# A change to a kernel

A Trainium2 kernel in Tile for eight cores. Each change is traced through the code before it is run; then its result is given, and at the end why.

## The inputs

From the reference program:

~~~python
kernel_name = 'mk_decoder_postln_d1_seqx_r4_24ba00'
~~~

The reference program's inputs, by name, type and shape, before any split over the cores:

~~~text
x: bfloat16 [8, 256, 256]
ctx_1024: bfloat16 [8, 256, 256]
L0_attn_W_kv: bfloat16 [256, 64]
L0_attn_g_kv: bfloat16 [64]
L0_attn_W_kdec: bfloat16 [64, 256]
L0_attn_W_vdec: bfloat16 [64, 256]
L0_attn_W_q: bfloat16 [256, 128]
L0_attn_W_qdec: bfloat16 [128, 256]
L0_attn_W_krope: bfloat16 [256, 512]
L0_attn_W_qrope: bfloat16 [128, 512]
L0_attn_W_o: bfloat16 [256, 256]
L0_xattn_W: bfloat16 [256, 256]
L0_xattn_b: bfloat16 [256]
L0_ffn_Wg: bfloat16 [256, 8]
L0_ffn_bg: bfloat16 [8]
L0_ffn_W1: bfloat16 [8, 256, 1024]
L0_ffn_b1: bfloat16 [8, 1024]
L0_ffn_W2: bfloat16 [8, 1024, 256]
L0_ffn_b2: bfloat16 [8, 256]
~~~

## The kernel

This version passes the check below.

~~~python
import numpy as np
import ml_dtypes
import concourse.bass as bass
import concourse.tile as tile
from concourse import mybir
BF = mybir.dt.bfloat16
F32 = mybir.dt.float32
F16 = mybir.dt.float16
I32 = mybir.dt.int32
U32 = mybir.dt.uint32
AF = mybir.ActivationFunctionType
OP = mybir.AluOpType
AX = mybir.AxisListType
ET = mybir.EngineType
CORES = ("core_a", "core_b", "hbm")
def input_shard_spec():
    return {"x": (CORES, None, None), "ctx_1024": (CORES, None, None)}
def _tables():
    inv = 1.0 / 10000.0 ** (np.arange(0, 32, 2, dtype=np.float32) / 32)
    fr = np.outer(np.arange(256, dtype=np.float32), inv)
    cos = np.cos(np.concatenate([fr, fr], -1)).T
    sin = np.sin(np.concatenate([fr, fr], -1)).T.copy()
    sin[:16] *= -1
    cos, sin = np.tile(cos, (4, 1)), np.tile(sin, (4, 1))
    rope = np.concatenate([cos, sin], 1).reshape(128, 2, 2, 128).transpose(0, 2, 1, 3).reshape(128, 512)
    par = (np.arange(128) // 16) % 2
    msk = np.stack([1 - par, par], 1).astype(np.float32)
    return [m.astype(ml_dtypes.bfloat16) for m in (rope, msk)]
def kernel(tc, ins, outs):
    nc = tc.nc
    PE, ACT, DVE, POOL, SP = nc.tensor, nc.scalar, nc.vector, nc.gpsimd, nc.sync
    ctx_ = []
    def open_(g):
        p = g.__enter__()
        ctx_.append(g)
        return p
    sb = open_(tc.sbuf_pool(name="sb", bufs=1))
    wk = open_(tc.sbuf_pool(name="wk", bufs=3))
    pb = open_(tc.psum_pool(name="pb", bufs=2))
    po = open_(tc.psum_pool(name="po", bufs=3))
    pj = open_(tc.psum_pool(name="pj", bufs=1))
    def big(dt=F32):
        return pb.tile([128, 2, 512] if dt == F32 else [128, 2, 1024], dt, tag="big", name="big")
    def small(dt=F32):
        return po.tile([128, 512] if dt == F32 else [128, 1024], dt, tag="small", name="small")
    c_rope, c_misc = [nc.inline_tensor(m, name="ctab%d" % i) for i, m in enumerate(_tables())]
    def load(eng, name, shape, src):
        t = sb.tile(shape, BF, name=name)
        eng.dma_start(out=t[:], in_=src)
        return t
    def kp(w):
        return ins[w].rearrange("(k p) n -> p k n", p=128)
    sched = tc.manual_schedule()
    sched.__enter__()
    ACT.preload_act_table_set("natural_log_exp_and_others")
    wz = sb.tile([128, 512], BF, name="wz")
    DVE.memset(wz[:], 0.0)
    onest = sb.tile([128, 128], BF, name="onest")
    DVE.memset(onest[:], 1.0)
    identt = sb.tile([128, 128], BF, name="identt")
    maskt = sb.tile([128, 128], BF, name="maskt")
    lowert = sb.tile([128, 128], BF, name="lowert")
    ident, lower, ones = identt[:], lowert[:], onest[:]
    POOL.affine_select(ident, ones, [[-1, 128]], OP.is_equal, 0.0, base=0, channel_multiplier=1)
    POOL.affine_select(maskt[:], wz[:, 0:128], [[1, 128]], OP.is_ge, -1e30, base=0, channel_multiplier=-1)
    x_sb = load(SP, "x_sb", [128, 2, 256], ins["x"][0].rearrange("(t p) d -> p t d", p=128))
    wkv = sb.tile([128, 2, 128], BF, name="wkv")
    DVE.memset(wkv[:], 0.0)
    SP.dma_start(out=wkv[:, :, 0:64], in_=kp("L0_attn_W_kv"))
    wq = load(SP, "wq", [128, 2, 128], kp("L0_attn_W_q"))
    wqr = load(SP, "wqr", [128, 1, 512], kp("L0_attn_W_qrope"))
    wkr = load(SP, "wkr", [128, 2, 512], kp("L0_attn_W_krope"))
    wqd = load(POOL, "wqd", [128, 256], ins["L0_attn_W_qdec"][:, :])
    wkd = load(POOL, "wkd", [64, 256], ins["L0_attn_W_kdec"][:, :])
    gkv = sb.tile([128, 1], BF, name="gkv")
    DVE.memset(gkv[:], 0.0)
    POOL.dma_start(out=gkv[0:64, :], in_=ins["L0_attn_g_kv"].rearrange("(p o) -> p o", o=1))
    wqdP = sb.tile([128, 16, 32], BF, name="wqdP")
    wkdP = sb.tile([128, 16, 32], BF, name="wkdP")
    DVE.memset(wqdP[:], 0.0)
    DVE.memset(wkdP[:], 0.0)
    POOL.tensor_copy(wqdP[:, :, 0:16], wqd[:].rearrange("p (h i) -> p h i", i=16))
    POOL.tensor_copy(wkdP[0:64, :, 0:16], wkd[:].rearrange("p (h i) -> p h i", i=16))
    misc = load(POOL, "misc", [128, 2], c_misc[:, :])
    xb = load(POOL, "xb", [128, 256], ins["L0_xattn_b"][:].partition_broadcast(128))
    b2 = load(POOL, "b2", [8, 256], ins["L0_ffn_b2"][:, :])
    wg = load(POOL, "wg", [128, 2, 8], kp("L0_ffn_Wg"))
    bg = load(POOL, "bg", [128, 8], ins["L0_ffn_bg"][:].partition_broadcast(128))
    b1 = sb.tile([128, 128], BF, name="b1")
    DVE.memset(b1[:], 0.0)
    POOL.dma_start(out=b1[0:64, :], in_=ins["L0_ffn_b1"].rearrange("e (j f) -> (e j) f", f=128))
    rope = load(SP, "rope", [128, 2, 2, 128], c_rope.rearrange("p (t c n) -> p t c n", t=2, c=2))
    wvd = sb.tile([128, 256], BF, name="wvd")
    DVE.memset(wvd[:], 0.0)
    SP.dma_start(out=wvd[0:64, :], in_=ins["L0_attn_W_vdec"][:, :])
    c_sb = load(SP, "c_sb", [128, 2, 256], ins["ctx_1024"][0].rearrange("(t p) d -> p t d", p=128))
    wo = load(SP, "wo", [128, 2, 256], kp("L0_attn_W_o"))
    xw = load(SP, "xw", [128, 2, 256], kp("L0_xattn_W"))
    epsk = sb.tile([128, 1], F32, name="epsk")
    DVE.memset(epsk[:], 1e-6)
    epsl = sb.tile([128, 1], F32, name="epsl")
    DVE.memset(epsl[:], 1e-5)
    vaug = sb.tile([128, 2, 16, 17], BF, name="vaug")
    DVE.memset(vaug[:, :, :, 16:17], 1.0)
    caug = sb.tile([128, 2, 16, 17], BF, name="caug")
    DVE.memset(caug[:, :, :, 16:17], 1.0)
    w1 = sb.tile([128, 8, 2, 1024], BF, name="w1")
    w2 = sb.tile([128, 8, 8, 256], BF, name="w2")
    for e in range(8):
        SP.dma_start(out=w1[:, e], in_=ins["L0_ffn_W1"][e].rearrange("(k p) f -> p k f", p=128))
        SP.dma_start(out=w2[:, e], in_=ins["L0_ffn_W2"][e].rearrange("(j p) d -> p j d", p=128))
    def transposed(dst_of, src, evac):
        ps = small(BF)
        for k in range(2):
            PE.transpose(ps[:, k * 128:k * 128 + 128], src[:, k * 128:k * 128 + 128], ident)
        evac(dst_of, ps[:, 0:256].rearrange("p (k n) -> p k n", k=2))
    def vcopy(d, s):
        DVE.tensor_copy(d, s)
    def acopy(d, s):
        ACT.copy(d, s)
    xT = sb.tile([128, 2, 256], BF, name="xT")
    junkp = pj.tile([128, 512], F32, name="junkp")
    def fill(n, w=512):
        for _ in range(n):
            PE.matmul(junkp[:, 0:w], wz[:, 0:128], wz[:, 0:w], start=True, stop=True)
    fill(5)
    transposed(xT[:, :, 0:128], x_sb[:, 0], acopy)
    transposed(xT[:, :, 128:256], x_sb[:, 1], vcopy)
    def rot(w, k, name):
        r = sb.tile([128, k, 512], BF, name=name)
        wv = w[:].rearrange("p k (h s i) -> p (k h) s i", s=2, i=16)
        rv = r[:].rearrange("p k (h s i) -> p (k h) s i", s=2, i=16)
        DVE.tensor_copy(rv[:, :, 0, :], wv[:, :, 1, :])
        DVE.tensor_copy(rv[:, :, 1, :], wv[:, :, 0, :])
        return r
    fill(1)
    pkt = big()
    pk = pkt[:, 0, 0:256]
    for k in range(2):
        PE.matmul(pk, wkv[:, k], xT[:, k], start=(k == 0), stop=(k == 1))
    pq = small()
    for k in range(2):
        PE.matmul(pq[:, 0:256], wq[:, k], xT[:, k], start=(k == 0), stop=(k == 1))
    sq = sb.tile([128, 256], BF, name="sq")
    ACT.activation(sq[:], pk, AF.Square)
    qcT = sb.tile([128, 256], BF, name="qcT")
    wqrR = rot(wqr, 1, "wqrR")
    DVE.tensor_copy(qcT[:], pq[:, 0:256])
    wkrR = rot(wkr, 2, "wkrR")
    pm = big()
    PE.matmul(pm[:, 0, 0:256], ones, sq[:], start=True, stop=True)
    fill(1)
    lnr = sb.tile([128, 256], F32, name="lnr")
    ACT.activation(lnr[:], pm[:, 0, 0:256], AF.Ln, bias=epsk[:], scale=1.0 / 64)
    rinv = sb.tile([128, 256], F32, name="rinv")
    ACT.activation(rinv[:], lnr[:], AF.Exp, scale=-0.5)
    kvT = sb.tile([128, 256], BF, name="kvT")
    SC1 = float(1.0 / np.sqrt(48.0))
    qkR = [sb.tile([128, 4, 2, 128], BF, name="qkR%d" % t) for t in range(2)]
    qkC = [sb.tile([128, 4, 2, 128], BF, name="qkC%d" % t) for t in range(2)]
    def unit_mm(t, g):
        ts = slice(t * 128, t * 128 + 128)
        gs = slice(g * 128, g * 128 + 128)
        ps = small()
        for i in range(2):
            for k in range(2):
                PE.matmul(ps[:, i * 256 + 128:i * 256 + 256], (wkrR if i else wkr)[:, k, gs], xT[:, k, ts],
                          start=(k == 0), stop=(k == 1))
        for i in range(2):
            PE.matmul(ps[:, i * 256:i * 256 + 128], (wqrR if i else wqr)[:, 0, gs], qcT[:, ts], start=True, stop=True)
        return ps
    def unit_raw(ps):
        raw = wk.tile([128, 512], BF, name="roperaw")
        ACT.copy(raw[:], ps[:])
        return raw
    def unit_rope(t, g, raw, via_act):
        if via_act:
            raw = unit_raw(raw)
        tmp = wk.tile([128, 512], BF, name="ropetmp")
        DVE.tensor_tensor(tmp[:].rearrange("p (c a n) -> p c a n", c=2, a=2), raw[:].rearrange("p (c a n) -> p c a n", c=2, a=2),
                          rope[:, t].unsqueeze(2).to_broadcast([128, 2, 2, 128]), OP.mult)
        return lambda: DVE.tensor_tensor(qkR[t][:, g].rearrange("p a n -> p (a n)"), tmp[:, 0:256], tmp[:, 256:512], OP.add)
    def unit(t, g, via_act):
        return unit_rope(t, g, unit_mm(t, g), via_act)
    def content(t, gp):
        ts = slice(t * 128, t * 128 + 128)
        pc = small()
        for gi in range(2):
            g = 2 * gp + gi
            o = pc[:, gi * 256:gi * 256 + 256]
            PE.matmul(o[:, 0:128], wqdP[:, 4 * g:4 * g + 4, :].rearrange("p h i -> p (h i)"), qcT[:, ts], start=True, stop=True)
            PE.matmul(o[:, 128:256], wkdP[:, 4 * g:4 * g + 4, :].rearrange("p h i -> p (h i)"), kvT[:, ts], start=True, stop=True)
        ACT.copy(qkC[t][:, 2 * gp:2 * gp + 2].rearrange("p b c n -> p (b c n)"), pc[:])
    def values(t):
        pv = small()
        PE.matmul(pv[:, 0:256], kvT[:, t * 128:t * 128 + 128], wvd[:], start=True, stop=True)
        ACT.copy(vaug[:, t, :, 0:16], pv[:, 0:256].rearrange("p (h i) -> p h i", i=16))
    def self_scores(t, todo):
        w = 128 * (t + 1) * len(todo[0][1])
        tiles = [big() for _ in todo]
        for ps, (rp, gps) in zip(tiles, todo):
            nm = 128 * len(gps)
            for ri in range(2):
                PE.matmul(ps[:, ri, 0:nm], ident, maskt[:].unsqueeze(1).to_broadcast([128, len(gps), 128]), start=True, stop=False)
        gps = todo[0][1]
        for kb in range(t, -1, -1):
            for gi, g in enumerate(gps):
                c0 = (gi + len(gps) * (kb != t)) * 128
                for src, first in ((qkC, True), (qkR, False)):
                    for ps, (rp, _) in zip(tiles, todo):
                        for ri in range(2):
                            r = 32 * (2 * rp + ri)
                            PE.matmul(ps[:, ri, c0:c0 + 128], src[kb][r:r + 32, g, 1, :], src[t][r:r + 32, g, 0, :],
                                      start=first and kb != t, stop=not first and (kb != t or gi == len(gps) - 1))
        res = []
        for ps, (rp, gps) in zip(tiles, todo):
            P = wk.tile([128, 2, w], BF, name="P%d" % t, bufs=4)
            ACT.activation(P[:], ps[:, :, 0:w], AF.Exp, scale=SC1)
            res.append((rp, gps, P))
        return res
    def self_av(t, o, rp, gps, P):
        nb = t + 1
        for ri in range(2):
            for gi, g in enumerate(gps):
                h = 4 * g + 2 * rp + ri
                for kb in range(nb):
                    c0 = (gi + len(gps) * (kb != t)) * 128
                    PE.matmul(o[:, h * 17:h * 17 + 17], P[:, ri, c0:c0 + 128], vaug[:, kb, h, :], start=(kb == 0), stop=(kb == nb - 1))
    rec = sb.tile([128, 4, 16], F32, name="rec")
    x1b = sb.tile([128, 2, 256], BF, name="x1b")
    x1T = sb.tile([128, 2, 256], BF, name="x1T")
    x2b = sb.tile([128, 2, 256], BF, name="x2b")
    x2T = sb.tile([128, 2, 256], BF, name="x2T")
    def ln_stats(z):
        st = wk.tile([128, 6], F32, name="st")
        DVE.bn_stats(st[:], z)
        mv = wk.tile([128, 2], F32, name="mv")
        DVE.bn_aggr(mv[:], st[:])
        return mv
    def ln_rstd(mv):
        rs = wk.tile([128, 1], F32, name="rs")
        ACT.activation(rs[:], mv[:, 1:2], AF.Ln, bias=epsl[:], scale=1.0)
        rs2 = wk.tile([128, 1], F32, name="rs2")
        ACT.activation(rs2[:], rs[:], AF.Exp, scale=-0.5)
        return rs2
    def ln_apply(out, z, mv, rs2):
        DVE.tensor_scalar(out, z, mv[:, 0:1], rs2[:], OP.subtract, OP.mult)
    def post(t, which, o):
        w, res, dst, dstT = ((wo, x_sb, x1b, x1T), (xwT, x1b, x2b, x2T))[which]
        ov = o[:, 0:272].rearrange("p (h i) -> p h i", i=17)
        rc = rec[:, 2 * which + t, :]
        DVE.reciprocal(rc.unsqueeze(2), ov[:, :, 16:17])
        att = wk.tile([128, 256], BF, name="att")
        DVE.tensor_tensor(att[:].rearrange("p (h i) -> p h i", i=16), ov[:, :, 0:16],
                          rc.unsqueeze(2).to_broadcast([128, 16, 16]), OP.mult)
        yield
        attT = wk.tile([128, 2, 128], BF, name="attT")
        transposed(attT[:], att[:], vcopy)
        yield
        pz = small()
        PE.matmul(pz[:, 0:256], ident, res[:, t], start=True, stop=False)
        if which:
            PE.matmul(pz[:, 0:256], ident, xb[:], start=False, stop=False)
        for k in range(2):
            PE.matmul(pz[:, 0:256], attT[:, k], w[:, k], start=False, stop=(k == 1))
        mv = ln_stats(pz[:, 0:256])
        yield
        rs2 = ln_rstd(mv)
        ln_apply(dst[:, t], pz[:, 0:256], mv, rs2)
        yield
        transposed(dstT[:, :, t * 128:t * 128 + 128], dst[:, t], vcopy)
        yield
    def x_scores(t, g, rp):
        ps = big()
        for par in range(2):
            for kb in range(2):
                c0 = (par * 2 + kb) * 128
                for ri in range(2):
                    r = 32 * (2 * rp + ri)
                    PE.matmul(ps[:, ri, c0:c0 + 128], ctxM[par][r:r + 32, g, kb * 128:kb * 128 + 128],
                              x1T[r:r + 32, g, t * 128:t * 128 + 128], start=True, stop=True)
        P = wk.tile([128, 2, 512], BF, name="Px", bufs=4)
        ACT.activation(P[:], ps[:], AF.Exp, scale=0.25)
        return P
    def x_av(t, o, g, rp, P):
        for ri in range(2):
            for par in range(2):
                h = 8 * g + 2 * (2 * rp + ri) + par
                for kb in range(2):
                    c0 = (par * 2 + kb) * 128
                    PE.matmul(o[:, h * 17:h * 17 + 17], P[:, ri, c0:c0 + 128], caug[:, kb, h, :], start=(kb == 0), stop=(kb == 1))
    ctxM = [sb.tile([128, 2, 256], BF, name="ctxM%d" % i) for i in range(2)]
    pm32 = sb.tile([128, 2], F32, name="pm32")
    xwT = sb.tile([128, 2, 256], BF, name="xwT")
    b2T = sb.tile([128, 2, 8], F32, name="b2T")
    ctxT = sb.tile([128, 2, 256], BF, name="ctxT")
    def prep_ctx():
        POOL.tensor_copy(pm32[:], misc[:])
        for t in range(2):
            transposed(ctxT[:, :, t * 128:t * 128 + 128], c_sb[:, t], vcopy)
        for i in range(2):
            POOL.tensor_scalar(ctxM[i][:], ctxT[:], pm32[:, i:i + 1], None, OP.mult)
    def prep_misc():
        for t in range(2):
            transposed(xwT[:, :, t * 128:t * 128 + 128], xw[:, t], vcopy)
        pbt = small(BF)
        for k in range(2):
            PE.transpose(pbt[:, k * 8:k * 8 + 8], b2[:, k * 128:k * 128 + 128], ident[0:8, 0:8])
        DVE.tensor_copy(b2T[:], pbt[:, 0:16].rearrange("p (k e) -> p k e", k=2))
    G01, G23 = (0, 1), (2, 3)
    jobs = [(g, rp) for g in range(2) for rp in range(2)]
    P0, P1, X0, X1 = [], [], [], []
    def s0(*todo):
        P0.extend(self_scores(0, todo))
    def s1(rp, gps):
        P1.extend(self_scores(1, [(rp, gps)]))
    def xs(t, i):
        (X0, X1)[t].append(jobs[i] + (x_scores(t, *jobs[i]),))
    DVE.scalar_tensor_tensor(kvT[:], pk, gkv[:, 0:1], rinv[:], OP.mult, OP.mult)
    a0 = unit(0, 0, False)
    a1 = unit(0, 1, True)
    a0(), a1()
    content(0, 0)
    a0 = unit(0, 2, False)
    a1 = unit(0, 3, True)
    a0(), a1()
    s0((0, G01), (1, G01))
    a0 = unit(1, 0, False)
    psu = unit_mm(1, 1)
    content(0, 1)
    a1 = unit_rope(1, 1, psu, True)
    a0(), a1()
    content(1, 0)
    s0((0, G23), (1, G23))
    values(0)
    a0 = unit(1, 2, False)
    psu = unit_mm(1, 3)
    a0()
    raw = unit_raw(psu)
    s1(0, G01)
    POOL.tensor_copy(caug[:, :, :, 0:16], c_sb[:].rearrange("p t (h i) -> p t h i", i=16))
    o0 = small()
    for a in P0:
        self_av(0, o0, *a)
    p00 = post(0, 0, o0)
    next(p00)
    unit_rope(1, 3, raw, False)()
    s1(1, G01)
    values(1)
    content(1, 1)
    next(p00)
    prep_ctx()
    s1(0, G23)
    next(p00)
    o1 = small()
    self_av(1, o1, *P1[0])
    next(p00)
    s1(1, G23)
    self_av(1, o1, *P1[1])
    fill(1)
    next(p00)
    self_av(1, o1, *P1[2])
    self_av(1, o1, *P1[3])
    xs(0, 0)
    p01 = post(1, 0, o1)
    next(p01)
    xs(0, 1)
    next(p01)
    prep_misc()
    xs(0, 2)
    next(p01)
    q0 = small()
    x_av(0, q0, *X0[0])
    next(p01)
    xs(0, 3)
    x_av(0, q0, *X0[1])
    fill(1)
    next(p01)
    x_av(0, q0, *X0[2])
    xs(1, 0)
    x_av(0, q0, *X0[3])
    p10 = post(0, 1, q0)
    next(p10)
    xs(1, 1)
    fill(1)
    xs(1, 2)
    next(p10)
    q1 = small()
    x_av(1, q1, *X1[0])
    xs(1, 3)
    x_av(1, q1, *X1[1])
    next(p10)
    x_av(1, q1, *X1[2])
    fill(1)
    x_av(1, q1, *X1[3])
    p11 = post(1, 1, q1)
    next(p11)
    next(p10)
    fill(1)
    next(p11)
    next(p10)
    next(p11)
    fill(2)
    next(p11)
    fill(2)
    next(p11)
    POOL.affine_select(lower, ones, [[1, 128]], OP.is_gt, 0.0, base=0, channel_multiplier=-1)
    iota5 = sb.tile([128, 512], F16, name="iota5")
    POOL.iota(iota5[:], [[1, 512]], base=0, channel_multiplier=0, allow_small_or_imprecise_dtypes=True)
    iota8 = sb.tile([128, 8], F32, name="iota8")
    POOL.iota(iota8[:], [[1, 8]], base=0, channel_multiplier=0, allow_small_or_imprecise_dtypes=True)
    xg = sb.tile([128, 2, 768], BF, name="xg")
    POOL.memset(xg[:, :, 512:768], 0.0)
    ye = [sb.tile([128, 2, 256], BF, name="ye%d" % i) for i in range(2)]
    for y in ye:
        POOL.memset(y[:], 0.0)
    sched.__exit__(None, None, None)
    def layernorm(z, out):
        mv = ln_stats(z)
        ln_apply(out, z, mv, ln_rstd(mv))
    pg = small()
    for t in range(2):
        for k in range(2):
            PE.matmul(pg[:, t * 8:t * 8 + 8], x2T[:, k, t * 128:t * 128 + 128], wg[:, k], start=(k == 0), stop=(k == 1))
    lg = sb.tile([128, 2, 8], F32, name="lg")
    DVE.tensor_tensor(lg[:], pg[:, 0:16].rearrange("p (t e) -> p t e", t=2),
                      bg[:].unsqueeze(1).to_broadcast([128, 2, 8]), OP.add)
    mx = sb.tile([128, 2, 8], F32, name="mx")
    ix = sb.tile([128, 2, 8], U32, name="ix")
    for t in range(2):
        DVE.max(mx[:, t], lg[:, t])
        DVE.max_index(ix[:, t], mx[:, t], lg[:, t])
    ixf = sb.tile([128, 2, 2, 1], F32, name="ixf")
    DVE.tensor_copy(ixf[:], ix[:, :, 0:2].unsqueeze(3))
    oh = sb.tile([128, 4, 2, 8], BF, name="oh")
    ixb = ixf[:].rearrange("p t r o -> p (t r) o").to_broadcast([128, 4, 8])
    i8b = iota8[:].unsqueeze(1).to_broadcast([128, 4, 8])
    DVE.tensor_tensor(oh[:, :, 0], i8b, ixb, OP.is_equal)
    DVE.tensor_tensor(oh[:, :, 1], i8b, ixb, OP.is_gt)
    pr = small()
    for i in range(4):
        PE.matmul(pr[:, 0:16], ones, oh[:, i].rearrange("p a e -> p (a e)"), start=(i == 0), stop=(i == 3))
    for i in range(2):
        PE.matmul(pr[:, 16:24], lower, oh[:, i, 0], start=(i == 0), stop=(i == 1))
    for i in range(4):
        PE.matmul(pr[:, 24:32], ones if i < 2 else lower, oh[:, i, 0], start=(i == 0), stop=(i == 3))
    cnt = sb.tile([128, 16], F32, name="cnt")
    DVE.tensor_copy(cnt[:], pr[:, 0:16])
    cnti = sb.tile([1, 16], I32, name="cnti")
    DVE.tensor_scalar(cnti[:, 0:8], cnt[0:1, 0:8], 1.0, None, OP.max)
    DVE.tensor_copy(cnti[:, 8:16], cnt[0:1, 8:16])
    pos = sb.tile([128, 2, 8], F32, name="pos")
    DVE.tensor_tensor(pos[:], pr[:, 16:32].rearrange("p (t e) -> p t e", t=2),
                      cnt[:, 8:16].unsqueeze(1).to_broadcast([128, 2, 8]), OP.add)
    psel = sb.tile([128, 2, 2, 8], F32, name="psel")
    for t in range(2):
        DVE.tensor_tensor(psel[:, t], oh[:, 2 * t:2 * t + 2, 0, :], pos[:, t].unsqueeze(1).to_broadcast([128, 2, 8]), OP.mult)
    pp = sb.tile([128, 2, 2], F32, name="pp")
    DVE.tensor_reduce(pp[:], psel[:], AX.X, OP.add)
    dl = sb.tile([128, 2], F32, name="dl")
    DVE.tensor_tensor(dl[:], mx[:, :, 1], mx[:, :, 0], OP.subtract)
    wts = sb.tile([128, 2, 2], F32, name="wts")
    ee = sb.tile([128, 2], F32, name="ee")
    ACT.activation(ee[:], dl[:], AF.Exp)
    junk = sb.tile([128, 2], F32, name="junk")
    ACT.activation(junk[:], ee[:], AF.Gelu)
    e1 = sb.tile([128, 2], F32, name="e1")
    DVE.tensor_scalar(e1[:], ee[:], 1.0, None, OP.add)
    DVE.reciprocal(wts[:, 0], e1[:])
    DVE.tensor_tensor(wts[:, 1], wts[:, 0], ee[:], OP.mult)
    G = sb.tile([128, 2, 512], BF, name="G")
    T = sb.tile([128, 2, 512], BF, name="T")
    for t in range(2):
        a0 = wk.tile([128, 512], BF, name="a0")
        DVE.tensor_scalar(a0[:], iota5[:], pp[:, t, 0:1], None, OP.is_equal)
        DVE.scalar_tensor_tensor(G[:, t], iota5[:], pp[:, t, 1:2], a0[:], OP.is_equal, OP.add)
    px = big()
    for k in range(2):
        for t in range(2):
            PE.matmul(px[:, k], x2b[:, t, k * 128:k * 128 + 128], G[:, t], start=(t == 0), stop=(t == 1))
    DVE.tensor_copy(xg[:, 0, 0:512], px[:, 0])
    ACT.copy(xg[:, 1, 0:512], px[:, 1])
    engs = [ET.PE, ET.Activation, ET.DVE]
    _, nreg = nc.values_load_multi_w_load_instructions(
        cnti[0:1, 0:8], engines=engs, min_val=1, max_val=256,
        skip_runtime_bounds_check_because="counts of tokens per expert")
    _, oreg = nc.values_load_multi_w_load_instructions(
        cnti[0:1, 8:16], engines=[ET.DVE], min_val=0, max_val=512,
        skip_runtime_bounds_check_because="prefix sums of counts")
    yT = sb.tile([128, 2, 768], BF, name="yT")
    hT = [sb.tile([128, 8, 256], BF, name="hT%d" % i) for i in range(2)]
    def mm1(e):
        n = nreg[e]
        s0, s1, s2 = (PE.shape_register(3 * e + i) for i in range(3))
        PE.move_shape([s0, s1, s2], [[(1, n)], [(0, n), (1, 2)], [(1, n), (256, 2)]])
        xe = xes[e]
        sa = ACT.shape_register(e)
        ACT.move_shape([sa], [[(1, n), (256, 4)]])
        for jh in range(2):
            ps = big()
            pv = ps[:].rearrange("p b (j n) -> p (b j) n", n=256)
            for b in range(2):
                c0 = e * 8 + jh * 4 + b * 2
                rhs = ident[:, c0:c0 + 2].unsqueeze(2).to_broadcast([128, 2, 256])
                PE.matmul(pv[:, 2 * b:2 * b + 2, :].shape_from_register(s2), b1[:], rhs.shape_from_register(s1),
                          start=True, stop=False)
                for jj in range(2):
                    j = jh * 4 + b * 2 + jj
                    for k in range(2):
                        PE.matmul(pv[:, 2 * b + jj, :].shape_from_register(s0), w1[:, e, k, j * 128:j * 128 + 128],
                                  xe[:, k, :].shape_from_register(s0),
                                  start=False, stop=(k == 1 and jj == 1))
            ACT.activation(hT[e % 2][:, jh * 4:jh * 4 + 4, :].shape_from_register(sa),
                           pv.shape_from_register(sa), AF.Gelu)
    def mm2(e):
        s0 = PE.shape_register(3 * e)
        sd = DVE.shape_register(e)
        DVE.move_shape([sd], [[(1, nreg[e])]])
        ps = small()
        for dt in range(2):
            for j in range(8):
                PE.matmul(ps[:, dt * 256:dt * 256 + 256].shape_from_register(s0), w2[:, e, j, dt * 128:dt * 128 + 128],
                          hT[e % 2][:, j, :].shape_from_register(s0), start=(j == 0), stop=(j == 7))
        for dt in range(2):
            DVE.tensor_scalar(ye[e % 2][:, dt, :].shape_from_register(sd),
                              ps[:, dt * 256:dt * 256 + 256].shape_from_register(sd),
                              b2T[:, dt, e:e + 1], None, OP.add)
        DVE.tensor_copy(yT[:, :, bass.ds(oreg[e], 256)], ye[e % 2][:])
    xes = [sb.tile([128, 2, 256], BF, name="xe%d" % e) for e in range(8)]
    with tc.manual_schedule(engines={ET.PE, ET.Activation, ET.DVE}):
        for e in range(8):
            DVE.tensor_copy(xes[e][:], xg[:, :, bass.ds(oreg[e], 256)])
        for t in range(2):
            t0 = wk.tile([128, 512], BF, name="t0")
            t1 = wk.tile([128, 512], BF, name="t1")
            DVE.tensor_scalar(t0[:], iota5[:], pp[:, t, 0:1], wts[:, 0, t:t + 1], OP.is_equal, OP.mult)
            DVE.tensor_scalar(t1[:], iota5[:], pp[:, t, 1:2], wts[:, 1, t:t + 1], OP.is_equal, OP.mult)
            DVE.tensor_tensor(T[:, t], t0[:], t1[:], OP.add)
        mm1(0)
        TT = sb.tile([128, 4, 256], BF, name="TT")
        for s in range(4):
            pt = small(BF)
            for t in range(2):
                PE.transpose(pt[:, t * 128:t * 128 + 128], T[:, t, s * 128:s * 128 + 128], ident)
            DVE.tensor_copy(TT[:, s], pt[:, 0:256])
        for e in range(1, 8):
            mm1(e)
            mm2(e - 1)
        mm2(7)
        ACT.preload_act_table_set("natural_log_exp_and_others")
    ys = sb.tile([128, 4, 256], BF, name="ys")
    py = big(BF)
    for s in range(4):
        for dt in range(2):
            PE.transpose(py[:, 0, s * 256 + dt * 128:s * 256 + dt * 128 + 128], yT[:, dt, s * 128:s * 128 + 128], ident)
    DVE.tensor_copy(ys[:], py[:, 0].rearrange("p (s n) -> p s n", s=4))
    mine = [sb.tile([128, 256], BF, name="mine%d" % t) for t in range(2)]
    every = [sb.tile([128, 8, 256], BF, name="every%d" % t) for t in range(2)]
    with tc.collective(replica_groups=[list(range(8))], shared_outs=[e[:] for e in every], sems=2) as cc:
        recv = cc.sems
        for t in range(2):
            pz = small()
            PE.matmul(pz[:, 0:256], ident, x2b[:, t], start=True, stop=False)
            for s in range(4):
                PE.matmul(pz[:, 0:256], TT[:, s, t * 128:t * 128 + 128], ys[:, s], start=False, stop=(s == 3))
            layernorm(pz[:, 0:256], mine[t][:])
            cc.remote_dma_broadcast_einops(every[t][:], mine[t][:], remote_sem=recv[t], repeat="R p f -> S p R f")
        for t in range(2):
            cc.wait_inc(recv[t], 16, acquire=[every[t][:]])
            SP.dma_start(out=outs[0].rearrange("b (t p) d -> t p b d", p=128)[t], in_=every[t][:])
    for g in reversed(ctx_):
        g.__exit__(None, None, None)
~~~

## The check

Each version is built for the chip and then run in the instruction-level simulator with its race detector on. The run must end, and the outputs must be finite and agree with the reference within bounds. A version can fail by a data race, a semaphore race, a deadlock, NaN or inf, wrong values, a read of memory that it has not written, or a refusal by the build. The simulator fills memory that was never written with NaN and refuses most reads of bytes that still belong to an earlier tile. Tile gives a tile its slot at its first write; tiles of one tag take their slots in the order in which the code first writes them, while other ready work may be reordered; a deadlock over slots is found when the kernel is built. The race detector takes semaphore waits and drains, with what follows from them, as order. Queue order serves between TensorE's matmuls and transposes, except in the row-tile case below; on another engine it does not order a compute instruction's write after an earlier compute instruction's read, whatever the distance. It also counts as data races, when nothing orders them, two engines on one PSUM bank and 32-partition quadrant, reads included; two matmuls from different row tiles of one tiling mode into one bank and quadrant; and two Pool instructions in which different Q7 cores both read or both write the same 16 partitions, the cores being counted from each operand's start partition. A wait on an engine's compute instruction covers its earlier compute instructions. Most reads of SBUF or PSUM bytes last written under another tensor's name are refused, padding included.

## Change 1, to the kernel above

~~~diff
--- before.py
+++ after.py
@@ -85,7 +85,7 @@
     xb = load(POOL, "xb", [128, 256], ins["L0_xattn_b"][:].partition_broadcast(128))
     b2 = load(POOL, "b2", [8, 256], ins["L0_ffn_b2"][:, :])
     wg = load(POOL, "wg", [128, 2, 8], kp("L0_ffn_Wg"))
-    bg = load(POOL, "bg", [128, 8], ins["L0_ffn_bg"][:].partition_broadcast(128))
+    bg = load(POOL, "bg", [1, 8], ins["L0_ffn_bg"].rearrange("(o n) -> o n", o=1))
     b1 = sb.tile([128, 128], BF, name="b1")
     DVE.memset(b1[:], 0.0)
     POOL.dma_start(out=b1[0:64, :], in_=ins["L0_ffn_b1"].rearrange("e (j f) -> (e j) f", f=128))
@@ -307,6 +307,27 @@
         for k in range(2):
             PE.transpose(pbt[:, k * 8:k * 8 + 8], b2[:, k * 128:k * 128 + 128], ident[0:8, 0:8])
         DVE.tensor_copy(b2T[:], pbt[:, 0:16].rearrange("p (k e) -> p k e", k=2))
+    iota5 = sb.tile([128, 512], F16, name="iota5")
+    iota8 = sb.tile([128, 8], F32, name="iota8")
+    mx = sb.tile([128, 2, 8], F32, name="mx")
+    ix = sb.tile([128, 2, 8], U32, name="ix")
+    oh = sb.tile([128, 2, 2, 2, 8], BF, name="oh")
+    ohs = sb.tile([128, 2, 2, 8], BF, name="ohs")
+    eg0 = sb.tile([128, 8], BF, name="eg0")
+    def route(t):
+        pg = small()
+        for k in range(2):
+            PE.matmul(pg[:, 0:8], x2T[:, k, t * 128:t * 128 + 128], wg[:, k], start=(k == 0), stop=False)
+        PE.matmul(pg[:, 0:8], ones[0:1, :], bg[:], start=False, stop=True)
+        DVE.max(mx[:, t], pg[:, 0:8])
+        DVE.max_index(ix[:, t], mx[:, t], pg[:, 0:8])
+        ixb = ix[:, t, 0:2].unsqueeze(2).to_broadcast([128, 2, 8])
+        i8b = iota8[:].unsqueeze(1).to_broadcast([128, 2, 8])
+        DVE.tensor_tensor(oh[:, t, 0], i8b, ixb, OP.is_equal)
+        DVE.tensor_tensor(oh[:, t, 1], i8b, ixb, OP.is_gt)
+        DVE.tensor_tensor(ohs[:, t], oh[:, t, :, 0], oh[:, t, :, 1], OP.add)
+        if t == 0:
+            DVE.tensor_tensor(eg0[:], ohs[:, 0, 0], ohs[:, 0, 1], OP.add)
     G01, G23 = (0, 1), (2, 3)
     jobs = [(g, rp) for g in range(2) for rp in range(2)]
     P0, P1, X0, X1 = [], [], [], []
@@ -317,6 +338,9 @@
     def xs(t, i):
         (X0, X1)[t].append(jobs[i] + (x_scores(t, *jobs[i]),))
     DVE.scalar_tensor_tensor(kvT[:], pk, gkv[:, 0:1], rinv[:], OP.mult, OP.mult)
+    POOL.affine_select(lower, ones, [[1, 128]], OP.is_gt, 0.0, base=0, channel_multiplier=-1)
+    POOL.iota(iota5[:], [[1, 512]], base=0, channel_multiplier=0, allow_small_or_imprecise_dtypes=True)
+    POOL.iota(iota8[:], [[1, 8]], base=0, channel_multiplier=0, allow_small_or_imprecise_dtypes=True)
     a0 = unit(0, 0, False)
     a1 = unit(0, 1, True)
     a0(), a1()
@@ -400,100 +424,85 @@
     next(p11)
     next(p10)
     next(p11)
+    route(0)
     fill(2)
     next(p11)
     fill(2)
     next(p11)
-    POOL.affine_select(lower, ones, [[1, 128]], OP.is_gt, 0.0, base=0, channel_multiplier=-1)
-    iota5 = sb.tile([128, 512], F16, name="iota5")
-    POOL.iota(iota5[:], [[1, 512]], base=0, channel_multiplier=0, allow_small_or_imprecise_dtypes=True)
-    iota8 = sb.tile([128, 8], F32, name="iota8")
-    POOL.iota(iota8[:], [[1, 8]], base=0, channel_multiplier=0, allow_small_or_imprecise_dtypes=True)
-    xg = sb.tile([128, 2, 768], BF, name="xg")
-    POOL.memset(xg[:, :, 512:768], 0.0)
-    ye = [sb.tile([128, 2, 256], BF, name="ye%d" % i) for i in range(2)]
-    for y in ye:
-        POOL.memset(y[:], 0.0)
-    sched.__exit__(None, None, None)
-    def layernorm(z, out):
-        mv = ln_stats(z)
-        ln_apply(out, z, mv, ln_rstd(mv))
-    pg = small()
-    for t in range(2):
-        for k in range(2):
-            PE.matmul(pg[:, t * 8:t * 8 + 8], x2T[:, k, t * 128:t * 128 + 128], wg[:, k], start=(k == 0), stop=(k == 1))
-    lg = sb.tile([128, 2, 8], F32, name="lg")
-    DVE.tensor_tensor(lg[:], pg[:, 0:16].rearrange("p (t e) -> p t e", t=2),
-                      bg[:].unsqueeze(1).to_broadcast([128, 2, 8]), OP.add)
-    mx = sb.tile([128, 2, 8], F32, name="mx")
-    ix = sb.tile([128, 2, 8], U32, name="ix")
-    for t in range(2):
-        DVE.max(mx[:, t], lg[:, t])
-        DVE.max_index(ix[:, t], mx[:, t], lg[:, t])
-    ixf = sb.tile([128, 2, 2, 1], F32, name="ixf")
-    DVE.tensor_copy(ixf[:], ix[:, :, 0:2].unsqueeze(3))
-    oh = sb.tile([128, 4, 2, 8], BF, name="oh")
-    ixb = ixf[:].rearrange("p t r o -> p (t r) o").to_broadcast([128, 4, 8])
-    i8b = iota8[:].unsqueeze(1).to_broadcast([128, 4, 8])
-    DVE.tensor_tensor(oh[:, :, 0], i8b, ixb, OP.is_equal)
-    DVE.tensor_tensor(oh[:, :, 1], i8b, ixb, OP.is_gt)
+    route(1)
     pr = small()
-    for i in range(4):
-        PE.matmul(pr[:, 0:16], ones, oh[:, i].rearrange("p a e -> p (a e)"), start=(i == 0), stop=(i == 3))
-    for i in range(2):
-        PE.matmul(pr[:, 16:24], lower, oh[:, i, 0], start=(i == 0), stop=(i == 1))
-    for i in range(4):
-        PE.matmul(pr[:, 24:32], ones if i < 2 else lower, oh[:, i, 0], start=(i == 0), stop=(i == 3))
-    cnt = sb.tile([128, 16], F32, name="cnt")
-    DVE.tensor_copy(cnt[:], pr[:, 0:16])
+    gt1 = ohs[:, 1, 1].unsqueeze(1).to_broadcast([128, 2, 8])
+    PE.matmul(pr[:, 0:16], ones, ohs[:, 0].rearrange("p a e -> p (a e)"), start=True, stop=False)
+    PE.matmul(pr[:, 0:16], ones, ohs[:, 1].rearrange("p a e -> p (a e)"), start=False, stop=True)
+    pos = pr[:, 16:32].rearrange("p (t e) -> p t e", t=2)
+    PE.matmul(pos, ones, gt1, start=True, stop=False)
+    PE.matmul(pos[:, 0], lower, ohs[:, 0, 0], start=False, stop=False)
+    PE.matmul(pos[:, 0], ones, ohs[:, 0, 1], start=False, stop=False)
+    PE.matmul(pos[:, 1], lower, ohs[:, 1, 0], start=False, stop=False)
+    PE.matmul(pos[:, 1], ones, eg0[:], start=False, stop=True)
     cnti = sb.tile([1, 16], I32, name="cnti")
-    DVE.tensor_scalar(cnti[:, 0:8], cnt[0:1, 0:8], 1.0, None, OP.max)
-    DVE.tensor_copy(cnti[:, 8:16], cnt[0:1, 8:16])
-    pos = sb.tile([128, 2, 8], F32, name="pos")
-    DVE.tensor_tensor(pos[:], pr[:, 16:32].rearrange("p (t e) -> p t e", t=2),
-                      cnt[:, 8:16].unsqueeze(1).to_broadcast([128, 2, 8]), OP.add)
+    DVE.tensor_scalar(cnti[:, 0:8], pr[0:1, 0:8], 1.0, None, OP.max)
+    DVE.tensor_copy(cnti[:, 8:16], pr[0:1, 8:16])
     psel = sb.tile([128, 2, 2, 8], F32, name="psel")
-    for t in range(2):
-        DVE.tensor_tensor(psel[:, t], oh[:, 2 * t:2 * t + 2, 0, :], pos[:, t].unsqueeze(1).to_broadcast([128, 2, 8]), OP.mult)
+    DVE.tensor_tensor(psel[:], oh[:, :, 0], pos.unsqueeze(2).to_broadcast([128, 2, 2, 8]), OP.mult)
     pp = sb.tile([128, 2, 2], F32, name="pp")
     DVE.tensor_reduce(pp[:], psel[:], AX.X, OP.add)
-    dl = sb.tile([128, 2], F32, name="dl")
-    DVE.tensor_tensor(dl[:], mx[:, :, 1], mx[:, :, 0], OP.subtract)
-    wts = sb.tile([128, 2, 2], F32, name="wts")
-    ee = sb.tile([128, 2], F32, name="ee")
-    ACT.activation(ee[:], dl[:], AF.Exp)
-    junk = sb.tile([128, 2], F32, name="junk")
-    ACT.activation(junk[:], ee[:], AF.Gelu)
-    e1 = sb.tile([128, 2], F32, name="e1")
-    DVE.tensor_scalar(e1[:], ee[:], 1.0, None, OP.add)
-    DVE.reciprocal(wts[:, 0], e1[:])
-    DVE.tensor_tensor(wts[:, 1], wts[:, 0], ee[:], OP.mult)
-    G = sb.tile([128, 2, 512], BF, name="G")
-    T = sb.tile([128, 2, 512], BF, name="T")
-    for t in range(2):
-        a0 = wk.tile([128, 512], BF, name="a0")
-        DVE.tensor_scalar(a0[:], iota5[:], pp[:, t, 0:1], None, OP.is_equal)
-        DVE.scalar_tensor_tensor(G[:, t], iota5[:], pp[:, t, 1:2], a0[:], OP.is_equal, OP.add)
-    px = big()
-    for k in range(2):
-        for t in range(2):
-            PE.matmul(px[:, k], x2b[:, t, k * 128:k * 128 + 128], G[:, t], start=(t == 0), stop=(t == 1))
-    DVE.tensor_copy(xg[:, 0, 0:512], px[:, 0])
-    ACT.copy(xg[:, 1, 0:512], px[:, 1])
-    engs = [ET.PE, ET.Activation, ET.DVE]
+    engs = [ET.PE, ET.Activation]
     _, nreg = nc.values_load_multi_w_load_instructions(
         cnti[0:1, 0:8], engines=engs, min_val=1, max_val=256,
         skip_runtime_bounds_check_because="counts of tokens per expert")
     _, oreg = nc.values_load_multi_w_load_instructions(
-        cnti[0:1, 8:16], engines=[ET.DVE], min_val=0, max_val=512,
+        cnti[0:1, 8:16], engines=[ET.DVE, ET.Activation], min_val=0, max_val=512,
         skip_runtime_bounds_check_because="prefix sums of counts")
-    yT = sb.tile([128, 2, 768], BF, name="yT")
+    xgs = [sb.tile([128, 768], BF, name="xgs%d" % k) for k in range(2)]
+    for k in range(2):
+        POOL.memset(xgs[k][:, 512:768], 0.0)
+    dl = sb.tile([128, 2], F32, name="dl")
+    wts = sb.tile([128, 2, 2], F32, name="wts")
+    ee = sb.tile([128, 2], F32, name="ee")
+    e1 = sb.tile([128, 2], F32, name="e1")
+    junk = sb.tile([128, 2], F32, name="junk")
+    for h in range(2):
+        hs = slice(h * 256, h * 256 + 256)
+        px = big()
+        n = 0
+        for t in range(2):
+            for r in range(2):
+                a = wk.tile([128, 256], BF, name="a0", bufs=8)
+                DVE.tensor_scalar(a[:], iota5[:, hs], pp[:, t, r:r + 1], None, OP.is_equal)
+                PE.matmul(px[:, 0, 0:256], x2b[:, t, 0:128], a[:], start=(n == 0), stop=(n == 3))
+                n += 1
+                PE.matmul(px[:, 1, 0:256], x2b[:, t, 128:256], a[:], start=(n == 1), stop=(n == 4))
+        if h == 0:
+            DVE.tensor_tensor(dl[:], mx[:, :, 1], mx[:, :, 0], OP.subtract)
+            ACT.activation(ee[:], dl[:], AF.Exp)
+            ACT.activation(junk[:], ee[:], AF.Gelu)
+        DVE.tensor_copy(xgs[0][:, hs], px[:, 0, 0:256])
+        ACT.copy(xgs[1][:, hs], px[:, 1, 0:256])
+    DVE.tensor_scalar(e1[:], ee[:], 1.0, None, OP.add)
+    DVE.reciprocal(wts[:, 0], e1[:])
+    DVE.tensor_tensor(wts[:, 1], wts[:, 0], ee[:], OP.mult)
+    T = sb.tile([128, 2, 512], BF, name="T")
+    for t in range(2):
+        t0 = wk.tile([128, 512], BF, name="t0")
+        t1 = wk.tile([128, 512], BF, name="t1")
+        POOL.tensor_scalar(t0[:], iota5[:], pp[:, t, 0:1], wts[:, 0, t:t + 1], OP.is_equal, OP.mult)
+        POOL.tensor_scalar(t1[:], iota5[:], pp[:, t, 1:2], wts[:, 1, t:t + 1], OP.is_equal, OP.mult)
+        POOL.tensor_tensor(T[:, t], t0[:], t1[:], OP.add)
+    yTs = [sb.tile([128, 768], BF, name="yT%d" % k) for k in range(2)]
     hT = [sb.tile([128, 8, 256], BF, name="hT%d" % i) for i in range(2)]
+    m2 = [junkp, small()]
+    PE.matmul(m2[1][:], wz[:, 0:128], wz[:], start=True, stop=True)
+    xes = [xgs]
+    for e in range(1, 8):
+        xe = [sb.tile([128, 256], BF, name="xe%d_%d" % (e, k)) for k in range(2)]
+        for k in range(2):
+            DVE.tensor_copy(xe[k][:], xgs[k][:, bass.ds(oreg[e], 256)])
+        xes.append(xe)
     def mm1(e):
         n = nreg[e]
         s0, s1, s2 = (PE.shape_register(3 * e + i) for i in range(3))
         PE.move_shape([s0, s1, s2], [[(1, n)], [(0, n), (1, 2)], [(1, n), (256, 2)]])
-        xe = xes[e]
         sa = ACT.shape_register(e)
         ACT.move_shape([sa], [[(1, n), (256, 4)]])
         for jh in range(2):
@@ -508,52 +517,47 @@
                     j = jh * 4 + b * 2 + jj
                     for k in range(2):
                         PE.matmul(pv[:, 2 * b + jj, :].shape_from_register(s0), w1[:, e, k, j * 128:j * 128 + 128],
-                                  xe[:, k, :].shape_from_register(s0),
+                                  xes[e][k][:, 0:256].shape_from_register(s0),
                                   start=False, stop=(k == 1 and jj == 1))
             ACT.activation(hT[e % 2][:, jh * 4:jh * 4 + 4, :].shape_from_register(sa),
                            pv.shape_from_register(sa), AF.Gelu)
-    def mm2(e):
+    def mm2(e, act):
         s0 = PE.shape_register(3 * e)
-        sd = DVE.shape_register(e)
-        DVE.move_shape([sd], [[(1, nreg[e])]])
-        ps = small()
+        ps = m2[e % 2]
         for dt in range(2):
             for j in range(8):
                 PE.matmul(ps[:, dt * 256:dt * 256 + 256].shape_from_register(s0), w2[:, e, j, dt * 128:dt * 128 + 128],
                           hT[e % 2][:, j, :].shape_from_register(s0), start=(j == 0), stop=(j == 7))
         for dt in range(2):
-            DVE.tensor_scalar(ye[e % 2][:, dt, :].shape_from_register(sd),
-                              ps[:, dt * 256:dt * 256 + 256].shape_from_register(sd),
-                              b2T[:, dt, e:e + 1], None, OP.add)
-        DVE.tensor_copy(yT[:, :, bass.ds(oreg[e], 256)], ye[e % 2][:])
-    xes = [sb.tile([128, 2, 256], BF, name="xe%d" % e) for e in range(8)]
-    with tc.manual_schedule(engines={ET.PE, ET.Activation, ET.DVE}):
-        for e in range(8):
-            DVE.tensor_copy(xes[e][:], xg[:, :, bass.ds(oreg[e], 256)])
-        for t in range(2):
-            t0 = wk.tile([128, 512], BF, name="t0")
-            t1 = wk.tile([128, 512], BF, name="t1")
-            DVE.tensor_scalar(t0[:], iota5[:], pp[:, t, 0:1], wts[:, 0, t:t + 1], OP.is_equal, OP.mult)
-            DVE.tensor_scalar(t1[:], iota5[:], pp[:, t, 1:2], wts[:, 1, t:t + 1], OP.is_equal, OP.mult)
-            DVE.tensor_tensor(T[:, t], t0[:], t1[:], OP.add)
-        mm1(0)
-        TT = sb.tile([128, 4, 256], BF, name="TT")
-        for s in range(4):
+            dst, src = yTs[dt][:, bass.ds(oreg[e], 256)], ps[:, dt * 256:dt * 256 + 256]
+            if act and dt:
+                ACT.activation(dst, src, AF.Identity, bias=b2T[:, dt, e:e + 1])
+            else:
+                DVE.tensor_scalar(dst, src, b2T[:, dt, e:e + 1], None, OP.add)
+    TT = sb.tile([128, 4, 256], BF, name="TT")
+    mm1(0)
+    for e in range(1, 8):
+        mm1(e)
+        mm2(e - 1, e < 7)
+        if e == 6:
             pt = small(BF)
-            for t in range(2):
-                PE.transpose(pt[:, t * 128:t * 128 + 128], T[:, t, s * 128:s * 128 + 128], ident)
-            DVE.tensor_copy(TT[:, s], pt[:, 0:256])
-        for e in range(1, 8):
-            mm1(e)
-            mm2(e - 1)
-        mm2(7)
-        ACT.preload_act_table_set("natural_log_exp_and_others")
+            for s in range(4):
+                for t in range(2):
+                    PE.transpose(pt[:, s * 256 + t * 128:s * 256 + t * 128 + 128], T[:, t, s * 128:s * 128 + 128], ident)
+            DVE.tensor_copy(TT[:], pt[:].rearrange("p (s n) -> p s n", s=4))
+    ACT.preload_act_table_set("natural_log_exp_and_others")
+    mm2(7, True)
     ys = sb.tile([128, 4, 256], BF, name="ys")
-    py = big(BF)
+    py = small(BF)
     for s in range(4):
         for dt in range(2):
-            PE.transpose(py[:, 0, s * 256 + dt * 128:s * 256 + dt * 128 + 128], yT[:, dt, s * 128:s * 128 + 128], ident)
-    DVE.tensor_copy(ys[:], py[:, 0].rearrange("p (s n) -> p s n", s=4))
+            PE.transpose(py[:, s * 256 + dt * 128:s * 256 + dt * 128 + 128], yTs[dt][:, s * 128:s * 128 + 128], ident)
+    DVE.tensor_copy(ys[:, 0:2], py[:, 0:512].rearrange("p (s n) -> p s n", s=2))
+    ACT.copy(ys[:, 2:4], py[:, 512:1024].rearrange("p (s n) -> p s n", s=2))
+    sched.__exit__(None, None, None)
+    def layernorm(z, out):
+        mv = ln_stats(z)
+        ln_apply(out, z, mv, ln_rstd(mv))
     mine = [sb.tile([128, 256], BF, name="mine%d" % t) for t in range(2)]
     every = [sb.tile([128, 8, 256], BF, name="every%d" % t) for t in range(2)]
     with tc.collective(replica_groups=[list(range(8))], shared_outs=[e[:] for e in every], sems=2) as cc:
~~~

### Trace

1. Hunks in order.
 - `bg` shrinks from a [128, 8] broadcast to a [1, 8] row.
 - `iota5`, `iota8`, `mx`, `ix`, `oh`, `ohs`, `eg0` and `route(t)` are new or moved. `route` uses a `small` bank and PE and DVE.
 - `lower` and both iotas move early on Pool.
 - `route(0)` goes between stages 3 and 4 of `p11`, and `route(1)` after stage 5.
 - Counts and positions are read straight from `pr`. DVE leaves `nreg`, and ACT joins `oreg`.
 - `xg` becomes two `xgs`, `G` becomes eight `a0` tiles, and `px` is built per half. `T` moves to Pool.
 - `m2 = [junkp, small()]` replaces the rotating `ps`, and `ye` goes. `yTs` is split, with ACT evacuating part of it.
 - `TT` moves to e == 6, and `py` becomes a `small`. The manual schedule now runs to `ys`.

2. `route`: `PE.matmul(pg[:, 0:8], ones[0:1, :], bg[:], start=False, stop=True)`. Here lhsT is [1, 128] and rhs is [1, 8], both starting at partition 0, so each token gets bg[e]. The bank sees K=128 matmuls, then one K=1 matmul at row 0. Do two row tiles of one tiling mode meet there? Only one small row tile touches the bank, and the others are full-array. Row order holds.

3. Readiness: `route(0)` reads `x2T[:, k, 0:128]`, written by stage 5 of `p10`. The calls on `p10` are one after `x_av`, one after `xs(1, 2)`, one after `x_av(1, q1, *X1[1])`, one after the first `next(p11)`, and one just before `next(p11); route(0)`: five. `route(1)` follows the fifth `next(p11)`. `iota8` is written on Pool far earlier. Closed.

4. `DVE.max` and `DVE.max_index` read PSUM fp32. `mx` is SBUF, so at most one tensor input is in PSUM, and the Trainium skill exempts the match-value pairs anyway. `ix` is U32 compared with F32 `iota8`. The skill states that VectorE converts integer operands to fp32, exactly below 2^24, so 0..7 compares correctly without `ixf`. A builder refusal of mixed input dtypes is not visible; mixed bf16 and fp32 inputs occur elsewhere.

5. Position algebra. `oh` is [p, t, a, r, e], and `ohs[:, t]` sums over r to [p, a, e]. `pr[:, 0:16]` is ones times (ohs0 + ohs1): the count and the prefix count. Then `pos` starts over 16 columns with ones*gt1. For t=0 it adds lower*eq0 + ones*gt0, and for t=1 lower*eq1 + ones*(eq0+gt0) through `eg0`. The old sum was offset + rank, plus the count of tile 0 for t=1. These are equal, and all the small integers are exact in bf16.

6. Does the second `start=True` in that bank hurt `pr[:, 0:16]`? It clears bits, not data, and that group is finished. The `pos` sub-matmuls land where bits are set on columns 16:32, so they add. DVE's first read of `pr` comes after all of these in code. Could DVE read columns 0:16 while PE still writes 16:32? Tile serializes same-bank pairs of two engines within a tensor, so this closes.

7. The `px` counter.
 - Trip 1: n=0, bank 0 start; n becomes 1, bank 1 start=(1==1).
 - Trip 2: n=1, no start; n=2, none.
 - Trip 4: n=3, bank 0 stop=(3==3); n=4, bank 1 stop.
 Each bank holds one group. The eight `a0` tiles have eight buffers, so none is reused. DVE evacuates bank 0 and ACT bank 1.

8. `xgs` columns 512:768 come from Pool's memset and 0:512 from the copies. The `xes` copies reach at most 512+256 = 768. `xes[0] = xgs` is right because the prefix of expert 0 is 0. All bytes are written under those names.

9. `mm2` now reads 256 columns per half while PE writes only n. Who wrote columns n..255? `junkp` is filled by `fill(n, w=512)` with zeros over all 512 columns, and `m2[1]` by `PE.matmul(m2[1][:], wz[:, 0:128], wz[:], ...)`. Later experts find finite stale sums there. `start` clears bits only, so the data stay readable. The surplus columns go into `yTs` past the expert's rows and are overwritten by the next expert. After expert 7 the surplus starts at 512 or beyond, and `py` reads only below 512. An empty expert with n=1 writes a column that the next expert covers. No NaN.

10. Order in `yTs[1]`: experts 0..5 on ACT, expert 6 on DVE (`e < 7` false at e=7), expert 7 on ACT. The writes overlap at register offsets, so correctness needs ACT5, DVE6, ACT7. Tile tracks WAW within one tile across engines, and these writes, whose register offsets all have the same bounded range (0 to 512), can only be taken as overlapping. `oreg` loads on both DVE and ACT. `nreg` is used only on PE and ACT after `sd` is gone. Closed.

11. PSUM conflict: DVE reads `ps[:, 0:256]` and ACT reads `ps[:, 256:512]`, one 2 KiB bank with all quadrants. Two readers would collide if unordered. `py` has the same shape: DVE takes 0:512 and ACT 512:1024, also one bank. The skill says any pair of different engines raises a collision, reads included. Tile's tracker serializes any same-bank pair of engines within a tensor, and both reads name the same tile. The second therefore waits. Closed by that ordering.

12. Slots of `small` (3), in first-write order from `p10` stage 2: transpose A, `q1` B, pz C, p11 transpose A, p10 transpose B, p11 pz C, `pg` A, p11 transpose B, `pg` A, `pr` C, `m2[1]` B, `pt` A, `py` C. Each previous holder's last read stands earlier in code: `q1` is read at p11 stage 1 before B returns, and p11's pz at stage 4 before C. `m2[1]` is held to `mm2(7)`, leaving two slots, which suffice.

13. Engine cycles under the manual order. PE: mm1(e), mm2(e-1), mm1(e+1). ACT: Gelu e twice, then evacuation e-1, which needs PE's mm2(e-1), issued before mm1(e+1). `hT[e % 2]` is rewritten by mm1(e) after mm2(e-2) was issued. The PE register load waits on DVE's `cnti`, which waits only on earlier PE matmuls. No cycle.

14. ACT tables: Exp, then Gelu on `junk`, then copies and Identity. The skill lists identity and copy as filler in every set, so Identity after the preload before `mm2(7, True)` is served. `bias=b2T[...]` is an fp32 [128, 1] operand.

15. Pool: `tensor_scalar` with `iota5` F16 and two fp32 pointer scalars, all in SBUF; output bf16. All start at partition 0, so each core works on its own partitions. `T` is read at e == 6 under Tile's wait. Whether Pool accepts is_equal then mult is not printed; the skill only places elementwise work there as slow, not illegal. SBUF falls, since `xes` loses an expert and `ye` and `G` go.

16. Weighing: no fault was followed to a failure. The riskiest access is the two-engine read of one bank in `mm2` and `py`, closed by Tile's same-bank ordering. The next is the read of columns past n, closed by the zero matmuls. The remaining doubt is operand acceptance for U32 `ix` and for Pool's comparison. The forecast is a pass.

Verdict before the run: it passes the check (chance of passing: 82 in 100).

### Result

The version passed the check.

## Why change 1 passed

A near version read memory that it had not written, or went out of bounds:

~~~text
concourse.bass_interp.WorkerFailure: Worker process crashed during simulation: 1 (exit code 1), 2 (exit code 1), 3 (exit code 1), 4 (exit code 1), 5 (exit code 1), 6 (exit code 1), 7 (exit code 1), 8 (exit code 1)
Worker 1 raised RuntimeError: Attempt to read data for sbuf tensor iota8_253 (id: 62) accessed memory that's uninitialized
(The other workers' errors are in this exception's `raised`, and on stderr.)
~~~

From that version to this one:

~~~diff
--- before.py
+++ after.py
@@ -339,4 +339,7 @@
         (X0, X1)[t].append(jobs[i] + (x_scores(t, *jobs[i]),))
     DVE.scalar_tensor_tensor(kvT[:], pk, gkv[:, 0:1], rinv[:], OP.mult, OP.mult)
+    POOL.affine_select(lower, ones, [[1, 128]], OP.is_gt, 0.0, base=0, channel_multiplier=-1)
+    POOL.iota(iota5[:], [[1, 512]], base=0, channel_multiplier=0, allow_small_or_imprecise_dtypes=True)
+    POOL.iota(iota8[:], [[1, 8]], base=0, channel_multiplier=0, allow_small_or_imprecise_dtypes=True)
     a0 = unit(0, 0, False)
     a1 = unit(0, 1, True)
@@ -428,7 +431,4 @@
     next(p11)
     route(1)
-    POOL.affine_select(lower, ones, [[1, 128]], OP.is_gt, 0.0, base=0, channel_multiplier=-1)
-    POOL.iota(iota5[:], [[1, 512]], base=0, channel_multiplier=0, allow_small_or_imprecise_dtypes=True)
-    POOL.iota(iota8[:], [[1, 8]], base=0, channel_multiplier=0, allow_small_or_imprecise_dtypes=True)
     pr = small()
     gt1 = ohs[:, 1, 1].unsqueeze(1).to_broadcast([128, 2, 8])
@@ -465,5 +465,5 @@
     for h in range(2):
         hs = slice(h * 256, h * 256 + 256)
-        px = small()
+        px = big()
         n = 0
         for t in range(2):
@@ -471,13 +471,13 @@
                 a = wk.tile([128, 256], BF, name="a0", bufs=8)
                 DVE.tensor_scalar(a[:], iota5[:, hs], pp[:, t, r:r + 1], None, OP.is_equal)
-                PE.matmul(px[:, 0:256], x2b[:, t, 0:128], a[:], start=(n == 0), stop=(n == 3))
+                PE.matmul(px[:, 0, 0:256], x2b[:, t, 0:128], a[:], start=(n == 0), stop=(n == 3))
                 n += 1
-                PE.matmul(px[:, 256:512], x2b[:, t, 128:256], a[:], start=(n == 1), stop=(n == 4))
+                PE.matmul(px[:, 1, 0:256], x2b[:, t, 128:256], a[:], start=(n == 1), stop=(n == 4))
         if h == 0:
             DVE.tensor_tensor(dl[:], mx[:, :, 1], mx[:, :, 0], OP.subtract)
             ACT.activation(ee[:], dl[:], AF.Exp)
             ACT.activation(junk[:], ee[:], AF.Gelu)
-        DVE.tensor_copy(xgs[0][:, hs], px[:, 0:256])
-        ACT.copy(xgs[1][:, hs], px[:, 256:512])
+        DVE.tensor_copy(xgs[0][:, hs], px[:, 0, 0:256])
+        ACT.copy(xgs[1][:, hs], px[:, 1, 0:256])
     DVE.tensor_scalar(e1[:], ee[:], 1.0, None, OP.add)
     DVE.reciprocal(wts[:, 0], e1[:])
~~~

The place most easily broken is `route(t)`: `DVE.tensor_tensor(oh[:, t, 0], i8b, ixb, OP.is_equal)` reads `iota8`, and `route(0)` and `route(1)` now run before the place where the iotas used to stand. This version puts `POOL.iota(iota8[:], [[1, 8]], ...)` right after the `kvT` line, ahead of both calls, so the bytes are written in code order first and Tile can make DVE wait for that write. The near version kept the iotas after `route(1)`. Its message, "sbuf tensor iota8_253 ... uninitialized", names the bytes those calls read; that the first is `route(0)` is likely, since the message gives no instruction.

A second difference also matters. The near version kept both `px` groups in one `small` bank. The second group's `start=(n == 1)` would clear the has_written bits of the whole 2 KiB bank (PSUM page), so the next matmul into columns 0:256 would overwrite the first product. On a chip wrong sums would follow; not run, as the `iota8` read stopped first. Here `px = big()` gives `px[:, 0, ...]` and `px[:, 1, ...]` a bank each.

On a chip. No chip run of this version is shown, and a pass in the simulator leaves that open.

The trace in hindsight. The forecast was right. Step 3 decided it, with "`iota8` is written on Pool far earlier", the very point on which the near version failed. Step 7 rightly found "Each bank holds one group" but did not say that one shared bank would lose the first product.



Recounts agree: five `next(p10)` calls, eight `a0` tiles, and experts 0 to 5 and 7 on ACT for `yTs[1]`. The result settles the doubts of steps 4 and 15: the U32 `ix` compare and Pool's `tensor_scalar` were accepted by the build. Steps 10 and 11 leaned on Tile's ordering, which the simulator pass bears out.

To carry over. When a block of reads is hoisted, check that every constant it uses is written above its new place; when two interleaved accumulation groups that each use `start` are placed on the same partitions, check that each has its own PSUM bank.
